# A change to a kernel

A Trainium2 kernel in raw Bass. Each change is traced through the code before it is run; then its result is given, and at the end why.

## The inputs

The reference program's inputs, by name, type and shape:

~~~text
x: float32 [16, 512, 128]
adj: float32 [512, 512]
L0_gnn_alpha_train: float32 [512]
L0_gnn_w: float32 [128, 128]
L0_gnn_d: float32 [128]
L0_gnn_fc_in_w: float32 [128, 128]
L0_gnn_fc_in_b: float32 [128]
L1_gnn_node_vec1: float32 [512, 10]
L1_gnn_node_vec2: float32 [10, 512]
L1_gnn_W: float32 [896, 128]
L1_gnn_b: float32 [128]
~~~

## The kernel

This version passes the check below. Parts that the changes do not touch are left out, as marked.

~~~python
import concourse.bass as bass
from concourse import mybir
from contextlib import ExitStack
from math import comb
def graph_resnorm_kernel(nc, x, xT, adjP, adjT, alpha, alphaB, wT, dvec, fcw, bin_, nv1T, nv2, W, bout, out):
    F32 = mybir.dt.float32
    F32R = mybir.dt.float32r
    ALU = mybir.AluOpType
    ACT = mybir.ActivationFunctionType
    AX = mybir.AxisListType
    P = nc.NUM_PARTITIONS
    B, N, D = x.shape
    NT = N // P
    GB = 4
    SIZES = (2, 4, 4, 4, 2)
    G = len(SIZES)
    STARTS = [sum(SIZES[:g]) for g in range(G + 1)]
    PLACE = [(g, b) for g in range(G) for b in range(SIZES[g])]
    RANK = nv1T.shape[0]
    STEPS = 8
    DT = 1.0 / STEPS
    EPS = 1e-5
    I3 = J3 = 3
    NP5 = 5
    PW = 3 * D
    NV = 4
    MIX = 3
    STAT = 2
    NORM1 = 3
    NORM2 = 4
    EDGE = GB * D
    FIRST_SLOT = [GB - SIZES[0]] + [0] * (G - 1)
    ctx = ExitStack()
    with ctx:
        def sb(name, shape, dt=F32):
            return ctx.enter_context(nc.sbuf_tensor(name, shape, dt))
        def pb(name, shape, dt=F32):
            return ctx.enter_context(nc.psum_tensor(name, shape, dt))
        def sem(name):
            return ctx.enter_context(nc.semaphore(name))
        def f32(ap):
            return ap.bitcast(F32)
        ident = sb("ident", [P, P])
        identdt = sb("identdt", [P, P])
        TA = [[sb(f"A{k}T_{part}", [P, NT, N], F32R) for part in ("hi", "lo")] for k in (1, 2, 3)]
        RC = [sb(f"R_{part}", [P, I3, J3 * D], F32R) for part in ("hi", "lo")]
        WC = [sb(f"WP_{part}", [P, NP5 * D], F32R) for part in ("hi", "lo")]
        wp = sb("wp", [P, NP5, D])
# ... lines 49 to 51 left out
        bias_c = sb("bias_c", [P, D])
        bmean = sb("bmean", [P, 1])
        g_bias = sb("g_bias", [P, NT, D])
        s1 = sb("s1", [P, NT])
# ... lines 56 to 66 left out
        U = [sb(f"U_{part}", [P, NT, GB * D + NV], F32R) for part in ("hi", "lo")]
# ... lines 68 to 80 left out
        sd = [sb(f"sd{l}", [P, NT, GB]) for l in (1, 2)]
        r2 = sb("r2", [P, NT, GB])
# ... lines 83 to 97 left out
        RF = sb("RF", [P, I3, J3, D])
        bias_sd = RF[:, 0, 0:2, :]
# ... lines 100 to 103 left out
        V = sb("V", [P, NT, I3 * NV])
        Vs = sb("Vs", [P, NT, 2 * NV], F32R)
        KS = 32
# ... lines 107 to 114 left out
        A = late[:, :, :, :].rearrange("p t b d -> p t (b d)")
        AT = Z0[:, :, :, :].rearrange("p t b d -> p t (b d)")
# ... lines 117 to 120 left out
        CU = slots[:, 0:3, :]
        CP = slots[:, 3:STEPS + 4, :]
# ... lines 123 to 156 left out
        z_made, relu_done, zmax_done, zneg_done, z_exp, zrec_done, a_done, coef_done, bias_step = map(
            sem, ("z_made", "relu_done", "zmax_done", "zneg_done", "z_exp", "zrec_done", "a_done", "coef_done",
                  "bias_step"))
# ... lines 160 to 166 left out
        sq1_done, ss1_step, rt1_done, sd1_step = map(sem, ("sq1_done", "ss1_step", "rt1_done", "sd1_step"))
        turn_made, hT_high, hT_low = map(sem, ("turn_made", "hT_high", "hT_low"))
        wide_made, mixed, tail_taken, adapt_sum, part_sum, res_full = map(
            sem, ("wide_made", "mixed", "tail_taken", "adapt_sum", "part_sum", "res_full"))
        sq2_done, ss2_step, rt2_done, nr2_step, out_ready = map(
            sem, ("sq2_done", "ss2_step", "rt2_done", "nr2_step", "out_ready"))
        tail_made, bias_scaled, last_taken, last_sum, last_full, out_last, out_pool = map(
            sem, ("tail_made", "bias_scaled", "last_taken", "last_sum", "last_full", "out_last", "out_pool"))
        stored = [sem(f"stored{i}") for i in range(NT)]
        L = G - 1
        ORDER = [("gate",), ("wT",), ("ATd", 0), ("C1@PE",), ("yf", 0), ("C2@PE",), ("yf", 1), ("splitx@ACT+DVE", 0),
# ... lines 178 to 233 left out
                 ("ss1", 3, 2), ("nr2", 2, 3), ("sq1", 3, 3), ("out", 2, 3), ("ss1", 3, 3), ("y1", 15),
                 ("W", 3, 0, 1), ("R", 14, 2), ("sq2", 3, 0), ("y2", 15), ("W", 3, 1, 0), ("T", 3, 2), ("R", 14, 3),
                 ("sd1", 3, 2), ("W", 3, 1, 1), ("ss2", 3, 0), ("sq2", 3, 1), ("R", 15, 0), ("R", 15, 1),
                 ("nr2", 3, 0), ("out@ACT+SP", 3, 0), ("ss2@DVE", 3, 1), ("out@DVE", 3, 0), ("W", 3, 2, 0),
                 ("ss2@ACT", 3, 1), ("out@SP", 3, 1), ("R@PE+DVE", 15, 2), ("sd1@DVE", 3, 3), ("T", 3, 3),
                 ("R@ACT", 15, 2), ("R", 15, 3), ("W", 3, 2, 1), ("nr2", 3, 1), ("sq2", 3, 2), ("out@ACT+DVE", 3, 1),
                 ("sd1@ACT", 3, 3), ("O1@PE+DVE", 4, 0), ("W@ACT+POOL", 3, 3, 0), ("O1@ACT+POOL", 4, 0), ("O1", 4, 1),
                 ("ss2", 3, 2), ("W@PE+DVE", 3, 3, 0), ("O1", 4, 2), ("nr2", 3, 2), ("O1", 4, 3), ("W", 3, 3, 1),
                 ("sq1", 4, 0), ("sq2", 3, 3), ("O2", 4, 0), ("O2", 4, 1), ("ss1@DVE", 4, 0), ("T", 4, 0),
                 ("ss1@ACT", 4, 0), ("sq1", 4, 1), ("out@SP", 3, 2), ("sd1@DVE", 4, 0), ("O2", 4, 2),
                 ("ss1@DVE", 4, 1), ("T", 4, 1), ("ss1@ACT", 4, 1), ("sd1@ACT", 4, 0), ("out@ACT", 3, 2),
                 ("sq1", 4, 2), ("ss2", 3, 3), ("out@DVE", 3, 2), ("sd1@DVE", 4, 1), ("O2", 4, 3), ("T", 4, 2),
                 ("ss1", 4, 2), ("sd1@ACT", 4, 1), ("nr2", 3, 3), ("sq1", 4, 3), ("W", 4, 0, 0), ("sd1", 4, 2),
                 ("out@ACT+SP", 3, 3), ("T@PE", 4, 3), ("W", 4, 1, 0), ("ss1@DVE", 4, 3), ("ss2@DVE", 4, 0),
                 ("T@ACT+DVE", 4, 3), ("out@DVE", 3, 3), ("sq2", 4, 0), ("ss1@ACT", 4, 3), ("sd1@DVE", 4, 3),
                 ("W", 4, 2, 0), ("ss2@ACT", 4, 0), ("sq2", 4, 1), ("sd1@ACT", 4, 3), ("ss2@DVE", 4, 1), ("WA", 4, 3),
                 ("W", 4, 3, 0), ("ss2@ACT", 4, 1), ("sq2", 4, 2), ("ss2", 4, 2), ("sq2", 4, 3), ("ss2", 4, 3),
                 ("nr2", 4, 2), ("out", 4, 0), ("out", 4, 1), ("out", 4, 2), ("nr2", 4, 3), ("out", 4, 3)]
        def places(*names):
            mine = [(name.partition("@"), index) for name, *index in ORDER]
            return {(stage, *index): i for i, (stage, index) in enumerate(
                (stage, index) for (stage, _, only), index in mine
                if stage in names and (not only or "PE" in only.split("+")))}
        left_at = places("y1", "y2", "O1", "O2")
        y_at = places("y1", "y2")
        w_at = places("W")
        last_left = left[left_at[("O2", L, 3)] % 2][:, :].rearrange("p (t c) -> p t c", t=2)
        last_parts = Z1[:, 0:2, 0:2, :]
        free_left = left[left_at[("O2", L, 2)] % 2]
        MIX_BANKS = [(wide, tail[:, :].rearrange("p (t c) -> p t c", t=2)),
                     (right_pair, free_left[:, :].rearrange("p (t c) -> p t c", t=2))]
        def mix_set(g, u):
            return u % 2 if g == L else 0
        def mix_before(g, u, at):
            return at - 1 if g == L and u else at
        CP_READY = {p: 1 if p == 1 else 2 if p == 2 else 3 if p < 5 else 4 for p in range(1, STEPS)}
        def places_of(g, u):
            return {(u % 2, 0), (u % 2, 1)} if SIZES[g] == GB else {(u // 2, u % 2)}
        def unit(tile, g, u):
            return tile[:, u % 2, :, :] if SIZES[g] == GB else tile[:, u // 2, 2 * (u % 2):2 * (u % 2) + 2, :]
        def own_place(g, u):
            return g == L and u >= 2
        def hT_unit(part, g, u):
            if own_place(g, u):
                return yT[0][part][:, 0, (u - 2) * 2 * D:(u - 1) * 2 * D].rearrange("p (b d) -> p b d", b=2)
            return unit(hT[part], g, u)
        def turn_of(g, u):
            return left[left_at[("O2", L, 3)] % 2] if last_unit(g, u) else turn
        def res_unit(g, u):
            return Z1[:, u, 0:2, :] if own_place(g, u) else unit(res, g, u)
        def out_unit(g, u):
            return Z1[:, u, 0:2, :] if own_place(g, u) else unit(outb, g, u)
        def scaled_part(u):
            return Z0[:, u - 1, 0:2, :]
        def earlier(q):
            mine = places_of(*divmod(q, NT))
            if own_place(*divmod(q, NT)):
                return None
            return max((o for o in range(q) if places_of(*divmod(o, NT)) & mine), default=None)
        def slots_of(g):
            return slice(FIRST_SLOT[g], FIRST_SLOT[g] + SIZES[g])
        def columns_of(g):
            return slice(FIRST_SLOT[g] * D, (FIRST_SLOT[g] + SIZES[g]) * D + (0 if g else NV))
        def scaled_by_act(g, u):
            return g == L and u in ()
        def last_unit(g, u):
            return (g, u) == (L, NT - 1)
        def flat(tile):
            return tile.rearrange("p b d -> p (b d)")
        def three(pe, bank, weights, moving, first, last):
            pe.matmul(bank, weights[0], moving[0], start=first, stop=False)
            pe.matmul(bank, weights[0], moving[1], start=False, stop=False)
            return pe.matmul(bank, weights[1], moving[0], start=False, stop=last)
        def split_done(engine, n):
            engine.wait_ge(xs_low if n >= 2 else xd_low, n - 1 if n >= 2 else n + 1)
        def run(engine, stages):
            for name, *index in ORDER:
                stage, _, only = name.partition("@")
                if stage in stages and (not only or engine in only.split("+")):
                    stages[stage](*index)
# ... lines 314 to 318 left out
        def _(sp):
            def load_x(n):
                if n >= GB:
                    split_done(sp, n - GB)
                sp.dma_start(x_in[:, n % GB, :], x_v[:, n:n + 1, :].squeeze(1)).then_inc(x_loaded[n % GB], 16)
            def load_xT(n):
                if n >= GB:
                    sp.wait_ge(xts_low, n - GB + 1)
                sp.dma_start(xt_in[:, n % GB, :], xT_v[:, n:n + 1, :].squeeze(1)).then_inc(xt_loaded[n % GB], 16)
            def load(t):
                sp.dma_start(AT[:, t, :], adjT[t:t + 1, :, :].squeeze(0)).then_inc(adjT_loaded[t], 16)
            load(0)
            sp.dma_start(alpha_in[:, :], alpha.rearrange("(p t) -> p t", t=NT)).then_inc(alpha_loaded, 16)
            sp.dma_start(dcol[:, 0:1], dvec.rearrange("(p a) -> p a", a=1)).then_inc(d_loaded, 16)
            for t in range(1, NT):
                load(t)
            load_x(1)
            for t in range(NT):
                sp.dma_start(A[:, t, :], adjP[t:t + 1, :, :].squeeze(0)).then_inc(adj_loaded[t], 16)
            sp.dma_start(fcw_in[:, :], fcw).then_inc(fcw_loaded, 16)
            sp.dma_start(b_in[:, :], bin_.rearrange("(p a) -> p a", a=1)).then_inc(b_loaded, 16)
            sp.dma_start(gi_row[:, :], alphaB).then_inc(row_loaded, 16)
            load_xT(0)
            load_xT(1)
            sp.wait_ge(nv_zeroed, 2)
            for part in range(3):
                rows = slice(KS * part, KS * part + RANK)
                sp.dma_start(nv_in[0][rows, :], nv1T).then_inc(nv_loaded, 16)
                sp.dma_start(nv_in[1][rows, :], nv2).then_inc(nv_loaded, 16)
            for n in (2, 3):
                load_x(n)
                load_xT(n)
            w_rows = W.rearrange("(m d) e -> d m e", d=D)
            sp.dma_start(wp[:, 0:3, :], w_rows[:, 0:3, :]).then_inc(wp_loaded, 16)
            sp.wait_ge(cp_made, 1)
            sp.dma_start(wp_more[:, :, :], w_rows[:, 3:5, :]).then_inc(wp_loaded, 16)
            sp.dma_start(wp[:, 3:5, :], w_rows[:, 5:7, :]).then_inc(wp_loaded, 16)
            sp.dma_start(bias_in[:, :], bout).then_inc(bout_loaded, 16)
            def next_x(n):
                if n - 2 + GB < B and n >= 2:
                    load_x(n - 2 + GB)
            def next_xT(n):
                if n - 1 + GB < B and n >= 1:
                    load_xT(n - 1 + GB)
            def store(g, u):
                q = NT * g + u
                if (g, u) == (L, 1):
                    sp.wait_ge(out_pool, 1)
                else:
                    sp.wait_ge(out_ready, q + 1 if q < NT * L + 2 else q)
                if last_unit(g, u):
                    sp.wait_ge(out_last, 1)
                sp.dma_start(out_v[:, STARTS[g]:STARTS[g + 1], u, :],
                             out_unit(g, u)).then_inc(stored[q % NT], 16)
            run("SP", {"splitx": next_x, "splitxT": next_xT, "out": store})
            for n in range(B - 2, B):
                if n + GB < B:
                    load_x(n + GB)
            for i in range(NT):
                sp.wait_ge(stored[i], 16 * G)
        @block.scalar
        def _(act):
# ... lines 381 to 384 left out
            def c1_copy():
                act.wait_ge(cp_made, 1)
                nc.scalar.activation(C1_SLOTS, turn[:, 0:2 * D].rearrange("p (k d) -> p k d", k=2),
                                     ACT.Copy).then_inc(cp_copied, 1)
            def c2_copy():
                act.wait_ge(cp_made, 2)
                nc.scalar.activation(C2_SLOTS, turn[:, 2 * D:4 * D].rearrange("p (k d) -> p k d", k=2),
                                     ACT.Copy).then_inc(cp_copied, 1)
            def c34_copy():
                act.wait_ge(cp_made, 3)
                nc.scalar.activation(CU[:, 2, :], turn[:, 2 * D:3 * D], ACT.Copy)
                nc.scalar.activation(CP[:, 3:5, :].rearrange("p k d -> p (k d)"), turn[:, 0:2 * D],
                                     ACT.Copy).then_inc(cp_copied, 1)
            def c58_copy():
                act.wait_ge(cp_made, 4)
                nc.scalar.activation(CP[:, 5:9, :].rearrange("p k d -> p (k d)"), tail[:, :],
                                     ACT.Copy).then_inc(cp_copied, 1)
            def at_split(t):
                act.wait_ge(at_ready, t + 1)
                nc.scalar.activation(TA[0][0][:, t, :], AT[:, t, :], ACT.Copy).then_inc(at_high, 1)
            def row_part():
                act.wait_ge(row_loaded, 16)
                nc.scalar.activation(gi_row[:, :], gi_row[:, :], ACT.Exp, scale=-1.0).then_inc(row_exp, 1)
            def nv_part():
                act.wait_ge(nv_loaded, 96)
                for i in range(2):
                    nc.scalar.activation(nv_s[i], nv_in[i], ACT.Copy).then_inc(nv_high, 1)
            def a_scale(t):
                act.wait_ge(adj_loaded[t], 16)
                act.wait_ge(gate_step, 5)
                nc.scalar.activation(A[:, t, :], A[:, t, :], ACT.Copy, scale=gcol[:, t:t + 1],
                                     accum_out=gs1[:, t:t + 1]).then_inc(a_scaled, 1)
            def a_high_part(t):
                act.wait_ge(a_ready, t + 1)
                nc.scalar.activation(As[0][:, t, :], A[:, t, :], ACT.Copy).then_inc(a_high, 1)
            def power_high(k, mt, bank):
                act.wait_ge(p_made, NT * (k - 2) + mt + 1)
                nc.scalar.activation(TA[k - 1][0][:, mt, :], bank, ACT.Copy,
                                     scale=gcol[:, mt:mt + 1] if k == 3 else 1.0).then_inc(p_high, 1)
            def power2(mt):
                power_high(2, mt, A2_BANKS[mt])
            def power3(mt):
                power_high(3, mt, wide[:, mt % 2, :])
            def r_high():
                act.wait_ge(r_level, STEPS + 3)
                nc.scalar.activation(RC[0][:, :, :], RF[:, :, :, :].rearrange("p i j d -> p i (j d)"),
                                     ACT.Copy).then_inc(rc_high, 1)
            def soft_exp(t):
                act.wait_ge(zneg_done, t + 1)
                if t:
                    act.wait_ge(a_done, t)
                nc.scalar.activation(prob[:, 0, :], relu[:, :], ACT.Exp, bias=zneg[:, t:t + 1],
                                     accum_out=zsum[:, t:t + 1]).then_inc(z_exp, 1)
            def soft_norm(t):
                act.wait_ge(zrec_done, t + 1)
                nc.scalar.activation(prob[:, 1, :], prob[:, 0, :], ACT.Copy, scale=zrec[:, t:t + 1],
                                     accum_out=a1[:, t:t + 1]).then_inc(a_done, 1)
            def wp_high():
                act.wait_ge(wp_mean, 3)
                nc.scalar.activation(WC[0][:, :], wp[:, :, :].rearrange("p m d -> p (m d)"),
                                     ACT.Copy).then_inc(wc_high, 1)
            def split_x(n):
                act.wait_ge(x_loaded[n % GB], 16 * (n // GB) + 16)
                if n >= 2:
                    act.wait_ge(left_made, left_at[("y2", n - 2)] + 1)
                nc.scalar.activation(xs[0][:, n % 2, :, :].rearrange("p t d -> p (t d)"), x_in[:, n % GB, :],
                                     ACT.Copy).then_inc(xs_high, 1)
            def split_xT(n):
                act.wait_ge(xts_scaled, n + 1)
                if n >= 2:
                    act.wait_ge(right_made, NT * (n - 1))
                nc.scalar.activation(yT[0][0][:, n % 2, :], xt_in[:, n % GB, :], ACT.Copy).then_inc(xts_high, 1)
            def y_high(i):
                def stage(n):
                    act.wait_ge(left_made, left_at[(f"y{i}", n)] + 1)
                    nc.scalar.activation(yT[i][0][:, n % 2, :], left[left_at[(f"y{i}", n)] % 2][:, :],
                                         ACT.Copy).then_inc(yT_high, 1)
                return stage
            def inner(n, t):
                g, b = PLACE[n]
                act.wait_ge(right_made, NT * n + t + 1)
                if (g > 1 and b == 0 or g == 1 and b == FIRST_SLOT[0]) and t == 0:
                    act.wait_ge(left_drained, left_at[("O1", g - 1, NT - 1)] + 1)
                b += FIRST_SLOT[g]
                bank = right[t % 2]
                nc.scalar.activation(Z2[0][:, t, b * D:(b + 1) * D], bank[:, 2 * D:3 * D], ACT.Copy)
                nc.scalar.activation(Z1[:, t, b, :], bank[:, D:2 * D], ACT.Copy).then_inc(right_copied, 1)
            def outer1(g, t):
                act.wait_ge(left_drained, left_at[("O1", g, t)] + 1)
                if g:
                    act.wait_ge(left_made, left_at[("O2", g - 1, NT - 1)] + 1)
                z = slots_of(g)
                nc.scalar.activation(U[0][:, t, z.start * D:z.stop * D], flat(Z1[:, t, z, :]),
                                     ACT.Copy).then_inc(u_high, 1)
            def square1(g, u):
                q = NT * g + u
# ... lines 481 to 496 left out
            def root1(g, u):
                act.wait_ge(ss1_step, STAT * (NT * g + u + 1))
                nc.scalar.activation(root[0][:, u, 0:SIZES[g]], var[0][:, u, 0:SIZES[g]], ACT.Sqrt).then_inc(rt1_done, 1)
            def turned(g, u):
                q = NT * g + u
                act.wait_ge(turn_made, q + 1)
                if earlier(q) is not None:
                    gb, ub = divmod(earlier(q), NT)
                    act.wait_ge(wide_made, w_at[("W", gb, ub, SIZES[gb] // 2 - 1)] + 1)
                nb = SIZES[g]
                nc.scalar.activation(flat(hT_unit(0, g, u)), turn_of(g, u)[:, 0:nb * D], ACT.Copy).then_inc(hT_high, 1)
            def mix(g, u, half):
                at = w_at[("W", g, u, half)]
                if last_unit(g, u):
                    return
                act.wait_ge(wide_made, at + 1)
                if at:
                    act.wait_ge(res_full, mix_before(g, u, at))
                tail_v, parts = MIX_BANKS[mix_set(g, u)][1], adapt[mix_set(g, u)]
                for m, factor in enumerate((a1, a2)):
                    last = nc.scalar.activation(parts[:, m, :, :], tail_v[:, :, m * D:(m + 1) * D],
                                                ACT.Copy, scale=factor[:, u:u + 1])
                if scaled_by_act(g, u):
                    last = nc.scalar.activation(scaled_part(u), MIX_BANKS[mix_set(g, u)][0][:, :, D:2 * D],
                                                ACT.Copy, scale=s1[:, u:u + 1])
                last.then_inc(tail_taken, 1)
            def mix_early(g, u):
                act.wait_ge(tail_made, 1)
                for m, factor in enumerate((a1, a2)):
                    nc.scalar.activation(last_parts[:, m, :, :], last_left[:, :, m * D:(m + 1) * D],
                                         ACT.Copy, scale=factor[:, u:u + 1]).then_inc(last_taken, 1)
            def deviation1(g, u):
                if last_unit(g, u):
                    act.wait_ge(bias_step, 3)
                    act.wait_ge(sd1_step, NORM1 * NT * G)
                    for b in range(SIZES[g]):
                        last = nc.scalar.activation(bias_sd[:, b, :], bias_c[:, :], ACT.Copy,
                                                    scale=sd[0][:, u, b:b + 1])
                    last.then_inc(bias_scaled, 1)
            def square2(g, u):
                q = NT * g + u
                nb = SIZES[g]
                if last_unit(g, u):
                    act.wait_ge(last_full, 1)
                else:
                    act.wait_ge(res_full, w_at[("W", g, u, nb // 2 - 1)] + 1)
                if g == L:
                    if u == 0:
                        act.wait_ge(ss2_step, STAT * (q - 1) + 1)
                    for b in range(nb):
                        last = nc.scalar.activation(sq[:, 1, b, :], res_unit(g, u)[:, b, :], ACT.Square,
                                                    scale=(4 * D) ** -0.5, accum_out=ss[1][:, u, b:b + 1])
                    last.then_inc(sq2_done, 1)
                    return
                if q:
                    act.wait_ge(ss2_step, STAT * (q - 1) + 1)
                nc.scalar.activation(sq[:, 1, 0:nb, :], res_unit(g, u), ACT.Square).then_inc(sq2_done, 1)
            def root2(g, u):
                act.wait_ge(ss2_step, STAT * (NT * g + u + 1))
                nc.scalar.activation(root[1][:, u, 0:SIZES[g]], var[1][:, u, 0:SIZES[g]], ACT.Sqrt,
                                     scale=1.0 / (4 * D) if g < L else 1.0).then_inc(rt2_done, 1)
            def scale2(g, u):
                if (g, u) == (L, 1):
                    return
                q = NT * g + u
                act.wait_ge(nr2_step, NORM2 * (q + 1))
                o = earlier(q)
                if o is not None:
                    act.wait_ge(stored[o % NT], 16 * (o // NT + 1))
                for b in range(1 if last_unit(g, u) else SIZES[g]):
                    last = nc.scalar.activation(out_unit(g, u)[:, b, :], res_unit(g, u)[:, b, :], ACT.Copy,
                                                scale=r2[:, u, b:b + 1])
                last.then_inc(out_ready, 1)
            run("ACT", {"AT": at_split, "row": row_part, "nv": nv_part, "As": a_scale, "Ah": a_high_part, "A2e": power2, "RC": r_high,
                 "C1": c1_copy, "C2": c2_copy, "C34": c34_copy, "C58": c58_copy,
                 "A3": power3, "softe": soft_exp, "softn": soft_norm, "wp": wp_high, "splitx": split_x, "splitxT": split_xT,
                 "y1": y_high(1), "y2": y_high(2), "R": inner, "O1": outer1, "sq1": square1, "ss1": root1,
                 "T": turned, "W": mix, "WA": mix_early, "sd1": deviation1, "sq2": square2, "ss2": root2, "out": scale2})
        @block.gpsimd
        def _(pool):
            nc.gpsimd.memset(ident[:, :], 0.0).then_inc(ident_step, 1)
            pool.wait_ge(ident_step, 1)
            nc.gpsimd.affine_select(out=ident[:, :], in_=ident[:, :], compare_op=ALU.not_equal, fill=1.0,
                                    base=0, pattern=[[-1, P]], channel_multiplier=1).then_inc(ident_step, 1)
            for k in range(STEPS + 1):
                last = nc.gpsimd.memset(binom[:, k:k + 1], float(comb(STEPS, k)))
            last.then_inc(binom_set, 1)
            for tile in nv_in:
                nc.gpsimd.memset(tile, 0.0).then_inc(nv_zeroed, 1)
            def a_split(t):
                pool.wait_ge(a_high, t + 1)
                nc.gpsimd.tensor_tensor(As[1][:, t, :], A[:, t, :], f32(As[0][:, t, :]),
                                        ALU.subtract).then_inc(a_low, 1)
            def wp_add():
                pool.wait_ge(wp_loaded, 48)
                pool.wait_ge(ident_step, 2)
                nc.gpsimd.tensor_tensor(wp[:, 0, :], wp[:, 0, :], ident[:, :], ALU.add).then_inc(wp_step, 1)
                nc.gpsimd.tensor_tensor(wp[:, 1:3, :], wp[:, 1:3, :], wp_more[:, :, :], ALU.add).then_inc(wp_step, 1)
            def wp_low():
                pool.wait_ge(wc_high, 1)
                nc.gpsimd.tensor_tensor(WC[1][:, :], wp[:, :, :].rearrange("p m d -> p (m d)"),
                                        f32(WC[0][:, :]), ALU.subtract).then_inc(wc_low, 1)
            def split_x(n):
                if n < 2:
                    return
                pool.wait_ge(xs_high, n + 1)
                nc.gpsimd.tensor_tensor(xs[1][:, n % 2, :, :].rearrange("p t d -> p (t d)"), x_in[:, n % GB, :],
                                        f32(xs[0][:, n % 2, :, :].rearrange("p t d -> p (t d)")),
                                        ALU.subtract).then_inc(xs_low, 1)
            def split_xT(n):
                xt = xt_in[:, n % GB, :]
                pool.wait_ge(xt_loaded[n % GB], 16 * (n // GB) + 16)
                if n == 0:
                    pool.wait_ge(row_ready, 1)
                nc.gpsimd.tensor_tensor(xt, xt, gi_row[:, :], ALU.mult).then_inc(xts_scaled, 1)
                pool.wait_ge(xts_high, n + 1)
                nc.gpsimd.tensor_tensor(yT[0][1][:, n % 2, :], xt_in[:, n % GB, :], f32(yT[0][0][:, n % 2, :]),
                                        ALU.subtract).then_inc(xts_low, 1)
            def outer1(g, t):
                pool.wait_ge(u_high, NT * g + t + 1)
                z = slots_of(g)
                columns = slice(z.start * D, z.stop * D)
                nc.gpsimd.tensor_tensor(U[1][:, t, columns], flat(Z1[:, t, z, :]), f32(U[0][:, t, columns]),
                                        ALU.subtract).then_inc(u_low, 1)
            def base(t):
                pool.wait_ge(gb_done, 1)
                pool.wait_ge(base_made, NT * (STARTS[2] - 1) + t + 1)
                nc.gpsimd.tensor_tensor(
                    Z0[:, t, :, :], Z0[:, t, :, :],
                    g_bias[:, t, :].unsqueeze(1).to_broadcast([P, GB, D]), ALU.add).then_inc(base_full, 1)
            def h_bias(u):
                pool.wait_ge(gb_done, 1)
                pool.wait_ge(left_drained, left_at[("O2", 0, u)] + 1)
                hu = unit(h, 0, u)
                nc.gpsimd.tensor_tensor(
                    hu, hu, g_bias[:, u, :].unsqueeze(1).to_broadcast([P, SIZES[0], D]), ALU.add).then_inc(h_full, 1)
            def mix(g, u, half):
                if last_unit(g, u):
                    return
                at = w_at[("W", g, u, half)]
                r = res_unit(g, u)[:, 2 * half:2 * half + 2, :]
                pool.wait_ge(tail_taken, at + 1)
                parts = adapt[mix_set(g, u)]
                nc.gpsimd.tensor_tensor(parts[:, 0, :, :], parts[:, 0, :, :], parts[:, 1, :, :],
                                        ALU.add).then_inc(adapt_sum, 1)
                pool.wait_ge(adapt_sum, at + 1)
                if scaled_by_act(g, u):
                    nc.gpsimd.tensor_tensor(parts[:, 0, :, :], parts[:, 0, :, :], scaled_part(u),
                                            ALU.add).then_inc(part_sum, 1)
                    pool.wait_ge(part_sum, u)
                pool.wait_ge(mixed, MIX * (at + 1))
                nc.gpsimd.tensor_tensor(r, r, parts[:, 0, :, :], ALU.add).then_inc(res_full, 1)
            def mix_early(g, u):
                pool.wait_ge(bias_scaled, 1)
                pool.wait_ge(last_taken, 1)
                nc.gpsimd.tensor_tensor(last_parts[:, 0, :, :], last_parts[:, 0, :, :], bias_sd,
                                        ALU.add).then_inc(last_sum, 1)
                pool.wait_ge(last_sum, 1)
                pool.wait_ge(last_taken, 2)
                nc.gpsimd.tensor_tensor(last_parts[:, 0, :, :], last_parts[:, 0, :, :], last_parts[:, 1, :, :],
                                        ALU.add).then_inc(last_sum, 1)
            def scale2(g, u):
                if (g, u) == (L, 1):
                    pool.wait_ge(nr2_step, NORM2 * (NT * L + 3))
                    o = earlier(NT * g + u)
                    pool.wait_ge(stored[o % NT], 16 * (o // NT + 1))
                    for b in range(SIZES[g]):
                        last = nc.gpsimd.tensor_scalar(out_unit(g, u)[:, b, :], res_unit(g, u)[:, b, :],
                                                       r2[:, u, b:b + 1], None, ALU.mult)
                    last.then_inc(out_pool, 1)
            run("POOL", {"Ah": a_split, "W": mix, "WA": mix_early, "out": scale2, "wpa": wp_add, "wp": wp_low, "splitx": split_x,
                 "splitxT": split_xT, "O1": outer1, "base": base, "hb": h_bias})
        @block.vector
        def _(dve):
            v = nc.vector
            v.memset(idle, 0.0).then_inc(idle_set, 1)
            dve.wait_ge(ident_step, 2)
            v.tensor_scalar(CP[:, 0, :], ident[:, :], -1.0 / D, None, ALU.add).then_inc(r_level, 1)
            dve.wait_ge(r_level, 1)
            v.tensor_scalar(identdt[:, :], CP[:, 0, :], DT, None, ALU.mult).then_inc(r_level, 1)
            v.memset(Qc[:, :, :], 0.0).then_inc(q_scaled, 1)
            dve.wait_ge(gate_exp, 1)
            v.tensor_scalar(gi[:, :], esum[:, :, 0], 1.0, 2.0 / DT, ALU.add, ALU.mult).then_inc(gate_step, 1)
            dve.wait_ge(gate_step, 1)
            v.tensor_scalar(cog[:, :], gi[:, :], 1.0 - DT, -1.0, ALU.mult, ALU.add).then_inc(gate_step, 1)
            def at_diagonal(t):
                dve.wait_ge(adjT_loaded[t], 16)
                if t == 0:
                    dve.wait_ge(gate_step, 2)
                v.scalar_tensor_tensor(AT[:, t, t * P:(t + 1) * P], ident[:, :], cog[:, t:t + 1],
                                       AT[:, t, t * P:(t + 1) * P], ALU.mult, ALU.add).then_inc(at_ready, 1)
            def at_split(t):
                dve.wait_ge(at_high, t + 1)
                v.tensor_tensor(TA[0][1][:, t, :], AT[:, t, :], f32(TA[0][0][:, t, :]),
                                ALU.subtract).then_inc(at_low, 1)
            def split_x(n):
                if n < 2:
                    dve.wait_ge(xs_high, n + 1)
                    v.tensor_tensor(xs[1][:, n, :, :].rearrange("p t d -> p (t d)"), x_in[:, n, :],
                                    f32(xs[0][:, n, :, :].rearrange("p t d -> p (t d)")),
                                    ALU.subtract).then_inc(xd_low, 1)
            def gate():
                v.reciprocal(gcol[:, :], gi[:, :]).then_inc(gate_step, 1)
                v.tensor_tensor(gi2[:, :], gi[:, :], gi[:, :], ALU.mult).then_inc(gate_step, 1)
                dve.wait_ge(gate_step, 4)
                v.tensor_scalar(ccol[:, :], gcol[:, :], -1.0, 1.0 - DT, ALU.mult, ALU.add).then_inc(gate_step, 1)
                v.tensor_scalar(epsg[:, :], gi2[:, :], EPS / 4, None, ALU.mult).then_inc(gate_step, 1)
            def wT_part():
                dve.wait_ge(w_loaded, 16)
# ... lines 706 to 708 left out
                dve.wait_ge(d_step, 1)
                v.tensor_scalar(wTmean[:, :], wTmean[:, :], -1.0 / D, None, ALU.mult).then_inc(d_step, 1)
                dve.wait_ge(d_step, 3)
                v.tensor_scalar(wT_in[:, 1, :], wT_in[:, 0, :], wTmean[:, 0:1], None, ALU.add)
                v.tensor_scalar(wTs[:, :], wT_in[:, 0, :], dcol[:, 1:2], DT, ALU.mult, ALU.mult).then_inc(d_step, 1)
            def nv_part():
                for i, part in ((0, 2), (1, 1)):
                    dve.wait_ge(nv_high, i + 1)
                    rows = slice(KS * part, KS * part + KS)
                    v.tensor_tensor(nv_s[i][rows, :], nv_in[i][rows, :], f32(nv_s[i][rows, :]),
                                    ALU.subtract).then_inc(nv_low, 1)
            def row_part():
                dve.wait_ge(row_exp, 1)
                v.tensor_scalar(gi_row[:, :], gi_row[:, :], 1.0, 2.0 / DT, ALU.add, ALU.mult).then_inc(row_ready, 1)
            def a_split(t):
                dve.wait_ge(a_scaled, t + 1)
                v.scalar_tensor_tensor(A[:, t, t * P:(t + 1) * P], ident[:, :], ccol[:, t:t + 1],
                                       A[:, t, t * P:(t + 1) * P], ALU.mult, ALU.add).then_inc(a_ready, 1)
            def power_low(k, mt, bank):
                dve.wait_ge(p_high, NT * (k - 2) + mt + 1)
                high, low = (part[:, mt, :] for part in TA[k - 1])
                if k == 3:
                    v.scalar_tensor_tensor(low, bank, gcol[:, mt:mt + 1], f32(high), ALU.mult,
                                           ALU.subtract).then_inc(p_low, 1)
                else:
                    v.tensor_tensor(low, bank, f32(high), ALU.subtract).then_inc(p_low, 1)
            def power2(mt):
                power_low(2, mt, A2_BANKS[mt])
# ... lines 737 to 765 left out
            def r_low():
                dve.wait_ge(rc_high, 1)
                v.tensor_tensor(RC[1][:, :, :], RF[:, :, :, :].rearrange("p i j d -> p i (j d)"),
                                f32(RC[0][:, :, :]), ALU.subtract).then_inc(rc_low, 1)
# ... lines 770 to 786 left out
            def vec():
                dve.wait_ge(v_made, 1)
                v.tensor_copy(Vrow0, wide[0:2 * NV, 0, :]).then_inc(v_rows, 1)
# ... lines 790 to 799 left out
            def vecT():
                dve.wait_ge(q_turned, 1)
                v.tensor_copy(Qrow[:, :], turn[0:I3 * NV, 0:D]).then_inc(q_copied, 1)
                dve.wait_ge(v_turned, 1)
                v.tensor_copy(Vrow, wide[0:I3 * NV, 1, :]).then_inc(v_copied, 1)
            def bias_part():
                made = wide[:, 1, :].rearrange("p (t d) -> p t d", t=NT)
                dve.wait_ge(gb_made, 1)
                v.tensor_copy(g_bias[:, :, :], made).then_inc(gb_done, 1)
            def soft(t):
                dve.wait_ge(z_made, t + 1)
                if t >= 1:
                    dve.wait_ge(z_exp, t)
                v.tensor_scalar(relu[:, :], tail[:, :], 0.0, None, ALU.max).then_inc(relu_done, 1)
                dve.wait_ge(relu_done, t + 1)
                v.tensor_reduce(zmax[:, t:t + 1], relu[:, :], AX.X, ALU.max).then_inc(zmax_done, 1)
                dve.wait_ge(zmax_done, t + 1)
                v.tensor_scalar(zneg[:, t:t + 1], zmax[:, t:t + 1], -1.0, None, ALU.mult).then_inc(zneg_done, 1)
            def soft_root(t):
                dve.wait_ge(z_exp, t + 1)
                v.reciprocal(zrec[:, t:t + 1], zsum[:, t:t + 1]).then_inc(zrec_done, 1)
# ... lines 821 to 834 left out
            def coef():
                dve.wait_ge(a_done, NT)
                v.tensor_tensor(a2[:, :], a1[:, :], a1[:, :], ALU.mult).then_inc(coef_done, 1)
            def y_low(i):
                def stage(n):
                    dve.wait_ge(yT_high, y_at[(f"y{i}", n)] + 1)
                    v.tensor_tensor(yT[i][1][:, n % 2, :], left[left_at[(f"y{i}", n)] % 2][:, :],
                                    f32(yT[i][0][:, n % 2, :]), ALU.subtract).then_inc(left_drained, 1)
                return stage
# ... lines 844 to 886 left out
            def sum1(g, u):
                q, nb = NT * g + u, SIZES[g]
                dve.wait_ge(sq1_done, q + 1)
                if g < L:
                    v.tensor_reduce(ss[0][:, u, 0:nb], sq[:, 0, 0:nb, :], AX.X, ALU.add).then_inc(ss1_step, 1)
                    dve.wait_ge(ss1_step, STAT * q + 1)
                v.tensor_scalar(var[0][:, u, 0:nb], ss[0][:, u, 0:nb], 1.0 / (4 * D), epsg[:, u:u + 1],
                                ALU.mult, ALU.add).then_inc(ss1_step, 1 if g < L else STAT)
            def deviation1(g, u):
                q, nb = NT * g + u, SIZES[g]
                at, step = (slice(None), u, slice(0, nb)), NORM1 * q
                dve.wait_ge(rt1_done, q + 1)
                v.reciprocal(inv[0][at], root[0][at]).then_inc(sd1_step, 1)
                dve.wait_ge(sd1_step, step + 1)
                if g == L:
                    for b in range(nb):
                        one = (slice(None), u, slice(b, b + 1))
                        last = v.scalar_tensor_tensor(sd[0][one], var[0][one], inv[0][one], root[0][one],
                                                      ALU.mult, ALU.add)
                    last.then_inc(sd1_step, 2)
                    return
                v.tensor_tensor(quo[0][at], var[0][at], inv[0][at], ALU.mult).then_inc(sd1_step, 1)
                dve.wait_ge(sd1_step, step + 2)
                v.tensor_tensor(sd[0][at], quo[0][at], root[0][at], ALU.add).then_inc(sd1_step, 1)
            def turned(g, u):
                dve.wait_ge(hT_high, NT * g + u + 1)
                nb = SIZES[g]
                v.tensor_tensor(flat(hT_unit(1, g, u)), turn_of(g, u)[:, 0:nb * D],
                                f32(flat(hT_unit(0, g, u))), ALU.subtract).then_inc(hT_low, 1)
            def mix(g, u, half):
                q, at = NT * g + u, w_at[("W", g, u, half)]
                r = res_unit(g, u)[:, 2 * half:2 * half + 2, :]
                pair = MIX_BANKS[mix_set(g, u)][0]
                if at == 0:
                    dve.wait_ge(bias_step, 3)
                    dve.wait_ge(coef_done, 1)
                if earlier(q) is not None and half == 0:
                    dve.wait_ge(out_ready, earlier(q) + 1)
                if half == 0:
                    dve.wait_ge(sd1_step, NORM1 * (q + 1))
                if last_unit(g, u):
                    dve.wait_ge(last_sum, 2)
                dve.wait_ge(wide_made, at + 1)
                if last_unit(g, u):
                    v.scalar_tensor_tensor(r, pair[:, :, D:2 * D], s1[:, u:u + 1], last_parts[:, 0, :, :],
                                           ALU.mult, ALU.add).then_inc(mixed, 1)
                    dve.wait_ge(mixed, MIX * at + 1)
                    v.scalar_tensor_tensor(r, pair[:, :, 2 * D:3 * D], s2[:, u:u + 1], r,
                                           ALU.mult, ALU.add).then_inc(mixed, 1)
                    dve.wait_ge(mixed, MIX * at + 2)
                    v.tensor_tensor(r, pair[:, :, 0:D], r, ALU.add).then_inc(last_full, 1)
                    return
                for t in range(2):
                    b = 2 * half + t
                    last = v.scalar_tensor_tensor(res_unit(g, u)[:, b, :], bias_c[:, :], sd[0][:, u, b:b + 1],
                                                  pair[:, t, 0:D], ALU.mult, ALU.add)
                last.then_inc(mixed, 1)
                dve.wait_ge(mixed, MIX * at + 1)
                if scaled_by_act(g, u):
                    v.scalar_tensor_tensor(r, pair[:, :, 2 * D:3 * D], s2[:, u:u + 1], r,
                                           ALU.mult, ALU.add).then_inc(mixed, 2)
                    return
                v.scalar_tensor_tensor(r, pair[:, :, D:2 * D], s1[:, u:u + 1], r,
                                       ALU.mult, ALU.add).then_inc(mixed, 1)
                dve.wait_ge(mixed, MIX * at + 2)
                v.scalar_tensor_tensor(r, pair[:, :, 2 * D:3 * D], s2[:, u:u + 1], r,
                                       ALU.mult, ALU.add).then_inc(mixed, 1)
            def sum2(g, u):
                q, nb = NT * g + u, SIZES[g]
# ... lines 956 to 964 left out
            def norm2(g, u):
# ... lines 966 to 969 left out
                dve.wait_ge(rt2_done, q + 1)
                v.reciprocal(inv[1][at], root[1][at]).then_inc(nr2_step, 1)
                dve.wait_ge(nr2_step, step + 1)
                if last_unit(g, u):
                    for b in range(nb):
                        one = (slice(None), u, slice(b, b + 1))
                        last = v.scalar_tensor_tensor(sd[1][one], var[1][one], inv[1][one], root[1][one],
                                                      ALU.mult, ALU.add)
                    last.then_inc(nr2_step, 2)
                else:
                    v.scalar_tensor_tensor(quo[1][at], var[1][at], 1.0 / (4 * D) if g < L else 1.0, inv[1][at],
                                           ALU.mult, ALU.mult).then_inc(nr2_step, 1)
                    dve.wait_ge(nr2_step, step + 2)
                    v.tensor_tensor(sd[1][at], quo[1][at], root[1][at], ALU.add).then_inc(nr2_step, 1)
                dve.wait_ge(nr2_step, step + 3)
                v.reciprocal(r2[at], sd[1][at]).then_inc(nr2_step, 9 if (g, u) == (L, 2) else 1)
            def scale2(g, u):
                if last_unit(g, u):
                    dve.wait_ge(nr2_step, NORM2 * NT * G)
                    for b in range(1, SIZES[g]):
                        last = v.tensor_scalar(out_unit(g, u)[:, b, :], res_unit(g, u)[:, b, :], r2[:, u, b:b + 1],
                                               None, ALU.mult)
                    last.then_inc(out_last, 1)
# ... lines 993 to 1001 left out
            def c1():
                pe.wait_ge(d_step, 4)
                pe.matmul(turn[:, 0:2 * D], wTs[:, :], wT_in[:, :, :].rearrange("p k d -> p (k d)"),
                          start=True, stop=True).then_inc(cp_made, 1)
            def c2():
                pe.wait_ge(cp_copied, 1)
                pe.matmul(turn[:, 2 * D:4 * D], CU[:, 0, :], C1_SLOTS, start=True, stop=True).then_inc(cp_made, 1)
            def c34():
                pe.wait_ge(cp_copied, 2)
                pe.matmul(turn[:, 2 * D:3 * D], CU[:, 1, :], CU[:, 1, :], start=True, stop=True)
                pe.matmul(turn[:, 0:2 * D], CU[:, 1, :], CP[:, 1:3, :].rearrange("p k d -> p (k d)"),
                          start=True, stop=True).then_inc(cp_made, 1)
            def c58():
                pe.wait_ge(cp_copied, 3)
                pe.matmul(tail[:, :], CU[:, 2, :], CP[:, 1:5, :].rearrange("p k d -> p (k d)"),
                          start=True, stop=True).then_inc(cp_made, 1)
# ... lines 1018 to 1030 left out
            def power2(kt):
                pe.wait_ge(a_low, kt + 1)
                for mt in range(NT):
                    last = three(pe, A2_BANKS[mt], [a[:, kt, mt * P:(mt + 1) * P] for a in As],
                                 [a[:, kt, :] for a in TA[0]], kt == 0, kt == NT - 1)
                    if kt == NT - 1:
                        last.then_inc(p_made, 1)
# ... lines 1038 to 1048 left out
            def vec():
                pe.wait_ge(v_init, 5)
                pe.wait_ge(p_low, NT + 3)
                for kt in range(NT):
                    pe.matmul(wide[0:2 * NV, 0, :], Vs[:, kt, :], TA[0][0][:, kt, :], start=kt == 0, stop=False)
                    last = pe.matmul(wide[0:NV, 0, :], Vs[:, kt, 0:NV], TA[0][1][:, kt, :],
                                     start=False, stop=kt == NT - 1)
                last.then_inc(v_made, 1)
            def vec_back():
                pe.wait_ge(v_rows, 1)
                for t in range(NT):
                    o = 256 + NV * t
                    last = pe.matmul(turn[:, o:o + NV], Vrow0[:, t * P:(t + 1) * P], fold[:, :], start=True, stop=True)
                last.then_inc(v_back, 1)
# ... lines 1063 to 1071 left out
            def bias_part():
                pe.wait_ge(q_copied, 1)
                pe.wait_ge(v_copied, 1)
                for t in range(NT):
                    last = pe.matmul(wide[:, 1, t * D:(t + 1) * D], Vrow[:, t * P:(t + 1) * P], Qrow[:, :],
                                     start=True, stop=True)
                last.then_inc(gb_made, 1)
            def soft(t):
                if t == 0:
                    pe.wait_ge(nv_low, 2)
                    pe.wait_ge(r_level, STEPS + 3)
                else:
                    pe.wait_ge(relu_done, t)
                pe.matmul(tail[:, :], nv_s[0][:, t * P:(t + 1) * P], nv_s[1], start=True, stop=True).then_inc(z_made, 1)
            def left_free(stage):
                if left_at[stage] >= 2:
                    pe.wait_ge(left_drained, left_at[stage] - 1)
# ... lines 1089 to 1195 left out
                def main(t):
                    return three(pe, pair[:, t, 0:PW], weights[t], [a[:, 0:PW] for a in WC], True, True)
                def adaptive(t):
                    return three(pe, tail_v[:, t, :], weights[t], [a[:, PW:NP5 * D] for a in WC], True, True)
# ... lines 1200 to 1207 left out
            def mix_early(g, u):
                pe.wait_ge(hT_low, NT * g + u + 1)
                for t in range(2):
                    last = three(pe, last_left[:, t, :], [hT_unit(part, g, u)[:, t, :] for part in range(2)],
                                 [a[:, PW:NP5 * D] for a in WC], True, True)
                last.then_inc(tail_made, 1)
# ... lines 1214 to 1217 left out
def kernel(x, adj, L0_gnn_alpha_train, L0_gnn_w, L0_gnn_d, L0_gnn_fc_in_w, L0_gnn_fc_in_b,
# ... lines 1219 to 1222 left out
    B, N, D = x.shape
    T = 4
    P = N // T
# ... lines 1226 to 1246 left out
    for name, a in arrays.items():
        a = np.ascontiguousarray(a)
        feeds[f"in_{name}"] = a
        args.append(nc.dram_tensor(f"in_{name}", a.shape, mybir.dt.from_np(a.dtype), kind="ExternalInput").ap())
    args.append(nc.dram_tensor("out", (B, N, D), mybir.dt.float32, kind="ExternalOutput").ap())
# ... lines 1252 to 1255 left out
~~~

## The check

Each version is built for the chip and then run in the instruction-level simulator with its race detector on. The run must end, and the outputs must be finite and agree with the reference within bounds. A version can fail by a data race, a semaphore race, a deadlock, NaN or inf, wrong values, a read of memory that it has not written, or a refusal by the build. The simulator fills memory that was never written with NaN and refuses most reads of bytes that still belong to an earlier tile.

## Change 1, to the kernel above

~~~diff
--- before.py
+++ after.py
@@ -246,9 +246,10 @@
                  ("ss1", 4, 2), ("sd1@ACT", 4, 1), ("nr2", 3, 3), ("sq1", 4, 3), ("W", 4, 0, 0), ("sd1", 4, 2),
                  ("out@ACT+SP", 3, 3), ("T@PE", 4, 3), ("W", 4, 1, 0), ("ss1@DVE", 4, 3), ("ss2@DVE", 4, 0),
                  ("T@ACT+DVE", 4, 3), ("out@DVE", 3, 3), ("sq2", 4, 0), ("ss1@ACT", 4, 3), ("sd1@DVE", 4, 3),
-                 ("W", 4, 2, 0), ("ss2@ACT", 4, 0), ("sq2", 4, 1), ("sd1@ACT", 4, 3), ("ss2@DVE", 4, 1), ("WA", 4, 3),
-                 ("W", 4, 3, 0), ("ss2@ACT", 4, 1), ("sq2", 4, 2), ("ss2", 4, 2), ("sq2", 4, 3), ("ss2", 4, 3),
-                 ("nr2", 4, 2), ("out", 4, 0), ("out", 4, 1), ("out", 4, 2), ("nr2", 4, 3), ("out", 4, 3)]
+                 ("W", 4, 2, 0), ("ss2@ACT", 4, 0), ("sq2", 4, 1), ("sd1@ACT", 4, 3), ("ss2@DVE", 4, 1),
+                 ("bias", 4, 3), ("WA", 4, 3), ("W", 4, 3, 0), ("ss2@ACT", 4, 1), ("sq2", 4, 2), ("ss2", 4, 2),
+                 ("sq2", 4, 3), ("ss2", 4, 3), ("nr2", 4, 2), ("out", 4, 0), ("scale", 4, 1), ("out", 4, 1),
+                 ("out", 4, 2), ("nr2", 4, 3), ("out", 4, 3)]
         def places(*names):
             mine = [(name.partition("@"), index) for name, *index in ORDER]
             return {(stage, *index): i for i, (stage, index) in enumerate(
@@ -523,16 +524,9 @@
             def mix_early(g, u):
                 act.wait_ge(tail_made, 1)
                 for m, factor in enumerate((a1, a2)):
-                    nc.scalar.activation(last_parts[:, m, :, :], last_left[:, :, m * D:(m + 1) * D],
-                                         ACT.Copy, scale=factor[:, u:u + 1]).then_inc(last_taken, 1)
-            def deviation1(g, u):
-                if last_unit(g, u):
-                    act.wait_ge(bias_step, 3)
-                    act.wait_ge(sd1_step, NORM1 * NT * G)
-                    for b in range(SIZES[g]):
-                        last = nc.scalar.activation(bias_sd[:, b, :], bias_c[:, :], ACT.Copy,
-                                                    scale=sd[0][:, u, b:b + 1])
-                    last.then_inc(bias_scaled, 1)
+                    last = nc.scalar.activation(last_parts[:, m, :, :], last_left[:, :, m * D:(m + 1) * D],
+                                                ACT.Copy, scale=factor[:, u:u + 1])
+                last.then_inc(last_taken, 1)
             def square2(g, u):
                 q = NT * g + u
                 nb = SIZES[g]
@@ -571,7 +565,7 @@
                  "C1": c1_copy, "C2": c2_copy, "C34": c34_copy, "C58": c58_copy,
                  "A3": power3, "softe": soft_exp, "softn": soft_norm, "wp": wp_high, "splitx": split_x, "splitxT": split_xT,
                  "y1": y_high(1), "y2": y_high(2), "R": inner, "O1": outer1, "sq1": square1, "ss1": root1,
-                 "T": turned, "W": mix, "WA": mix_early, "sd1": deviation1, "sq2": square2, "ss2": root2, "out": scale2})
+                 "T": turned, "W": mix, "WA": mix_early, "sq2": square2, "ss2": root2, "out": scale2})
         @block.gpsimd
         def _(pool):
             nc.gpsimd.memset(ident[:, :], 0.0).then_inc(ident_step, 1)
@@ -647,24 +641,25 @@
                 pool.wait_ge(mixed, MIX * (at + 1))
                 nc.gpsimd.tensor_tensor(r, r, parts[:, 0, :, :], ALU.add).then_inc(res_full, 1)
             def mix_early(g, u):
-                pool.wait_ge(bias_scaled, 1)
                 pool.wait_ge(last_taken, 1)
-                nc.gpsimd.tensor_tensor(last_parts[:, 0, :, :], last_parts[:, 0, :, :], bias_sd,
-                                        ALU.add).then_inc(last_sum, 1)
-                pool.wait_ge(last_sum, 1)
-                pool.wait_ge(last_taken, 2)
                 nc.gpsimd.tensor_tensor(last_parts[:, 0, :, :], last_parts[:, 0, :, :], last_parts[:, 1, :, :],
                                         ALU.add).then_inc(last_sum, 1)
-            def scale2(g, u):
-                if (g, u) == (L, 1):
-                    pool.wait_ge(nr2_step, NORM2 * (NT * L + 3))
-                    o = earlier(NT * g + u)
-                    pool.wait_ge(stored[o % NT], 16 * (o // NT + 1))
-                    for b in range(SIZES[g]):
-                        last = nc.gpsimd.tensor_scalar(out_unit(g, u)[:, b, :], res_unit(g, u)[:, b, :],
-                                                       r2[:, u, b:b + 1], None, ALU.mult)
-                    last.then_inc(out_pool, 1)
-            run("POOL", {"Ah": a_split, "W": mix, "WA": mix_early, "out": scale2, "wpa": wp_add, "wp": wp_low, "splitx": split_x,
+            def bias_last(g, u):
+                pool.wait_ge(bias_step, 3)
+                pool.wait_ge(sd1_step, NORM1 * NT * G)
+                for b in range(SIZES[g]):
+                    last = nc.gpsimd.tensor_scalar(bias_sd[:, b, :], bias_c[:, :], sd[0][:, u, b:b + 1],
+                                                   None, ALU.mult)
+                last.then_inc(bias_scaled, 1)
+            def scale_one(g, u):
+                pool.wait_ge(nr2_step, NORM2 * (NT * L + 3))
+                o = earlier(NT * g + u)
+                pool.wait_ge(stored[o % NT], 16 * (o // NT + 1))
+                for b in range(SIZES[g]):
+                    last = nc.gpsimd.tensor_scalar(out_unit(g, u)[:, b, :], res_unit(g, u)[:, b, :],
+                                                   r2[:, u, b:b + 1], None, ALU.mult)
+                last.then_inc(out_pool, 1)
+            run("POOL", {"Ah": a_split, "W": mix, "WA": mix_early, "bias": bias_last, "scale": scale_one, "wpa": wp_add, "wp": wp_low, "splitx": split_x,
                  "splitxT": split_xT, "O1": outer1, "base": base, "hb": h_bias})
         @block.vector
         def _(dve):
@@ -925,16 +920,19 @@
                 if half == 0:
                     dve.wait_ge(sd1_step, NORM1 * (q + 1))
                 if last_unit(g, u):
-                    dve.wait_ge(last_sum, 2)
+                    dve.wait_ge(bias_scaled, 1)
                 dve.wait_ge(wide_made, at + 1)
                 if last_unit(g, u):
-                    v.scalar_tensor_tensor(r, pair[:, :, D:2 * D], s1[:, u:u + 1], last_parts[:, 0, :, :],
+                    v.scalar_tensor_tensor(r, pair[:, :, D:2 * D], s1[:, u:u + 1], bias_sd,
                                            ALU.mult, ALU.add).then_inc(mixed, 1)
                     dve.wait_ge(mixed, MIX * at + 1)
                     v.scalar_tensor_tensor(r, pair[:, :, 2 * D:3 * D], s2[:, u:u + 1], r,
                                            ALU.mult, ALU.add).then_inc(mixed, 1)
                     dve.wait_ge(mixed, MIX * at + 2)
-                    v.tensor_tensor(r, pair[:, :, 0:D], r, ALU.add).then_inc(last_full, 1)
+                    v.tensor_tensor(r, pair[:, :, 0:D], r, ALU.add).then_inc(mixed, 1)
+                    dve.wait_ge(mixed, MIX * at + 3)
+                    dve.wait_ge(last_sum, 1)
+                    v.tensor_tensor(r, r, last_parts[:, 0, :, :], ALU.add).then_inc(last_full, 1)
                     return
                 for t in range(2):
                     b = 2 * half + t
~~~

### Trace

1. The hunks, in order.
- ORDER: `("bias", 4, 3)` is added before `("WA", 4, 3)`, and `("scale", 4, 1)` before `("out", 4, 1)`.
- ACT `mix_early`: one `last_taken` increment, after both copies, instead of two.
- ACT `deviation1` and its "sd1" key are removed, with its waits on `bias_step` and `sd1_step`.
- POOL: `mix_early` keeps one add, so `last_sum` ends at 1. `bias_last` writes `bias_sd` (in `RF`) and raises `bias_scaled`. `scale_one` replaces `scale2`.
- DVE `mix`, last unit: it waits on `bias_scaled`, starts from `bias_sd`, raises `mixed` a third time, waits for `last_sum` 1, adds `last_parts[:, 0]`, then raises `last_full`.

2. Do the new ORDER entries shift an index? `places` enumerates only entries whose stage is in `names`, and the printed calls name y1, y2, O1, O2 and W. "bias" and "scale" therefore renumber nothing in `left_at`, `y_at` or `w_at`. SP, ACT and POOL print their `run` dictionaries. The PE and DVE dictionaries, and part of ORDER, are left out, so whether another stage there already uses the key "bias" cannot be read. No conclusion is drawn from that.

3. Who writes `bias_sd`, and after what? POOL waits `sd1_step` >= NORM1 * NT * G = 3 * 4 * 5 = 60. DVE reaches 57 after unit (4,2); for (4,3) the reciprocal gives 58 and the last `scalar_tensor_tensor` adds 2, giving 60. VectorE is a strict FIFO queue by the Trainium skill's PSUM page, and the increment sits on the last of the two `sd[0]` writes, so both scalars are present. `bias_c` is covered by `bias_step` >= 3. The bytes are `RF[:, 0, 0:2, :]`, shape [P, 2, D], and each trip b = 0, 1 fills one [P, D] row.

4. Can POOL overwrite `RF` too early, now that ACT no longer writes it? `r_high` reads `RF` on ACT and raises `rc_high`; `r_low` on DVE waits for that and reads `RF`. Both precede DVE's deviation of (4,3), whose last write brings `sd1_step` to 60. That deviation also waits `rt1_done` >= 20, raised by ACT's root of (4,3), so ACT's earlier work is behind it as well. The wait on 60 orders the overwrite.

5. Are the POOL operands legal? `tensor_scalar(bias_sd[:, b, :], bias_c[:, :], sd[0][:, u, b:b + 1], None, ALU.mult)` has the form of the `r2` scaling that POOL already ran. `RF`, `bias_c` and `sd` all come from `sb`, so no PSUM operand reaches GpSimd. The two trips are independent; each Q7 core finishes its share of the first before the second, so the increment on the second covers both.

6. ACT `mix_early`: does losing the `sd1_step` wait expose `last_parts` = `Z1[:, 0:2, 0:2, :]`? ACT still waits `tail_made` 1. PE raises it after `hT_low` >= 20, which DVE raises in `turned(4, 3)`, placed after its O2 stages. POOL's earlier reads of `Z1` in `outer1` raise `u_low`; its PE consumer is in left-out lines. The kept wait on `tail_made`, which PE raises behind that consumer, carries that order, so it is no weaker than it was. The two copies fill m = 0 and m = 1, and ScalarE is strict FIFO, so `last_taken` = 1 after the second means both are written.

7. POOL `mix_early` waits `last_taken` >= 1 and adds slot 1 to slot 0. Its predecessors on the queue write `bias_sd`, which this add does not read, so no wait between Q7 cores is missing. The deleted `last_sum` wait guarded an add that is also gone. No printed wait asks for `last_taken` 2 or `last_sum` 2 any longer; PE's `mix` is partly left out.

8. DVE counts. The W halves number 4 for group 0, 24 for groups 1 to 3, and 4 for group 4, so the last `at` is 31. Unit (4,2) has `at` 30 and leaves `mixed` at 93. For the first unit, `at` 0, the values are 1, 2, 3 as before. In the last unit the three writes of `r` make 94, 95 and 96, and the waits are 94, 95 and `MIX * at + 3` = 96. Each in-place read of `r` follows a wait on the preceding write, as VectorE needs. The fourth instruction waits 96 and `last_sum` 1 before reading `last_parts[:, 0]`. Only it raises `last_full`, so ACT's `square2` sees the finished sum.

9. Shapes and places: `r` is `Z1[:, 3, 0:2, :]`, disjoint from `last_parts` in rows 0 and 1; `bias_sd` is [P, 2, D] like `r`. Could `r` be written before older readers of `Z1[:, 3]` finish? POOL's `outer1(4, 3)` waits for ACT's copy through `u_high` and precedes `bias_last` on POOL; DVE waits `bias_scaled`. Closed. Each PSUM instruction has one PSUM input.

10. A bank conflict from the looser order? DVE may now read `pair` while ACT still reads `last_left`. Set 3 % 2 = 1 makes `pair` the `right_pair` tile, and `last_left` is one of `left`. PE's write of `right_pair` is behind `wide_made` >= 32. Different PSUM tensors, so no shared access arises.

11. A cycle? POOL's order is W(4,2,0), bias, WA, W(4,3,0) returning, scale. Bias needs DVE's deviation of (4,3), earlier on DVE than W(4,2,0). WA needs ACT's WA, then PE's, then `hT_low` 20, also earlier on DVE. ACT's stages before WA need DVE's `ss2@DVE` of (4,0) and POOL's W(4,1,0), all ahead. DVE's last W then gets `bias_scaled` and `last_sum`. `scale_one` waits `nr2_step` >= 4 * 19 = 76, which comes after `last_full`; POOL has already finished WA by then. SP still waits `out_pool` 1, raised once. The chain ends.

12. Values: `s1`, `s2`, main, bias and adaptive terms each enter once; only fp32 summation order changes.

13. Forecast: the version should pass. The riskiest new access is DVE reading `bias_sd` that POOL wrote, closed by `dve.wait_ge(bias_scaled, 1)`, with POOL's own write closed by `pool.wait_ge(sd1_step, NORM1 * NT * G)`. The remaining doubt is the unseen stage dictionaries and PE's `mix`.

Verdict before the run: it passes the check (chance of passing: 86 in 100).

### Result

The version passed the check.

## Why change 1 passed

A near version deadlocked:

~~~text
DeadlockException: Deadlock detected!
simulate(): machine quiescent with 11 timeline(s) still parked — deadlock:
  Core 0: DVE is stuck at I-2812 (EventSemaphore, just before kernel.py:927): bias_scaled (Sem216) is 0 and must be >= 1. Nothing found on this core adds to it.
  Core 0: ACT is stuck at I-1130 (Activation, kernel.py:549): ss2_step (Sem211) is 36 and must be >= 38. DVE I-2822 (TensorScalarPtr, kernel.py:957) would add 2, but comes 7 instructions after I-2812, where DVE is stuck; 1 more instruction would add to it.
[cut]
~~~

From that version to this one:

~~~diff
--- before.py
+++ after.py
@@ -247,7 +247,8 @@
                  ("out@ACT+SP", 3, 3), ("T@PE", 4, 3), ("W", 4, 1, 0), ("ss1@DVE", 4, 3), ("ss2@DVE", 4, 0),
                  ("T@ACT+DVE", 4, 3), ("out@DVE", 3, 3), ("sq2", 4, 0), ("ss1@ACT", 4, 3), ("sd1@DVE", 4, 3),
-                 ("W", 4, 2, 0), ("ss2@ACT", 4, 0), ("sq2", 4, 1), ("sd1@ACT", 4, 3), ("ss2@DVE", 4, 1), ("WA", 4, 3),
-                 ("W", 4, 3, 0), ("ss2@ACT", 4, 1), ("sq2", 4, 2), ("ss2", 4, 2), ("sq2", 4, 3), ("ss2", 4, 3),
-                 ("nr2", 4, 2), ("out", 4, 0), ("out", 4, 1), ("out", 4, 2), ("nr2", 4, 3), ("out", 4, 3)]
+                 ("W", 4, 2, 0), ("ss2@ACT", 4, 0), ("sq2", 4, 1), ("sd1@ACT", 4, 3), ("ss2@DVE", 4, 1),
+                 ("bias", 4, 3), ("WA", 4, 3), ("W", 4, 3, 0), ("ss2@ACT", 4, 1), ("sq2", 4, 2), ("ss2", 4, 2),
+                 ("sq2", 4, 3), ("ss2", 4, 3), ("nr2", 4, 2), ("out", 4, 0), ("scale", 4, 1), ("out", 4, 1),
+                 ("out", 4, 2), ("nr2", 4, 3), ("out", 4, 3)]
         def places(*names):
             mine = [(name.partition("@"), index) for name, *index in ORDER]
@@ -644,22 +645,20 @@
                 nc.gpsimd.tensor_tensor(last_parts[:, 0, :, :], last_parts[:, 0, :, :], last_parts[:, 1, :, :],
                                         ALU.add).then_inc(last_sum, 1)
-            def deviation1(g, u):
-                if last_unit(g, u):
-                    pool.wait_ge(bias_step, 3)
-                    pool.wait_ge(sd1_step, NORM1 * NT * G)
-                    for b in range(SIZES[g]):
-                        last = nc.gpsimd.tensor_scalar(bias_sd[:, b, :], bias_c[:, :], sd[0][:, u, b:b + 1],
-                                                       None, ALU.mult)
-                    last.then_inc(bias_scaled, 1)
-            def scale2(g, u):
-                if (g, u) == (L, 1):
-                    pool.wait_ge(nr2_step, NORM2 * (NT * L + 3))
-                    o = earlier(NT * g + u)
-                    pool.wait_ge(stored[o % NT], 16 * (o // NT + 1))
-                    for b in range(SIZES[g]):
-                        last = nc.gpsimd.tensor_scalar(out_unit(g, u)[:, b, :], res_unit(g, u)[:, b, :],
-                                                       r2[:, u, b:b + 1], None, ALU.mult)
-                    last.then_inc(out_pool, 1)
-            run("POOL", {"Ah": a_split, "W": mix, "WA": mix_early, "sd1": deviation1, "out": scale2, "wpa": wp_add, "wp": wp_low, "splitx": split_x,
+            def bias_last(g, u):
+                pool.wait_ge(bias_step, 3)
+                pool.wait_ge(sd1_step, NORM1 * NT * G)
+                for b in range(SIZES[g]):
+                    last = nc.gpsimd.tensor_scalar(bias_sd[:, b, :], bias_c[:, :], sd[0][:, u, b:b + 1],
+                                                   None, ALU.mult)
+                last.then_inc(bias_scaled, 1)
+            def scale_one(g, u):
+                pool.wait_ge(nr2_step, NORM2 * (NT * L + 3))
+                o = earlier(NT * g + u)
+                pool.wait_ge(stored[o % NT], 16 * (o // NT + 1))
+                for b in range(SIZES[g]):
+                    last = nc.gpsimd.tensor_scalar(out_unit(g, u)[:, b, :], res_unit(g, u)[:, b, :],
+                                                   r2[:, u, b:b + 1], None, ALU.mult)
+                last.then_inc(out_pool, 1)
+            run("POOL", {"Ah": a_split, "W": mix, "WA": mix_early, "bias": bias_last, "scale": scale_one, "wpa": wp_add, "wp": wp_low, "splitx": split_x,
                  "splitxT": split_xT, "O1": outer1, "base": base, "hb": h_bias})
         @block.vector
~~~

The place most likely to break is the moved producer of `bias_scaled`. ACT's `deviation1` is gone, and DVE's last mix waits `dve.wait_ge(bias_scaled, 1)`. POOL must therefore really issue that producer. The rule is in the code: `run` calls a stage only where `stage in stages and (not only or engine in only.split("+"))`.

The near version hung `deviation1` on POOL's key "sd1". For the last unit, ORDER holds only `("sd1@DVE", 4, 3)` and `("sd1@ACT", 4, 3)`, so the filter drops it on POOL. The untagged `("sd1", 4, 2)` does reach POOL, but `if last_unit(g, u)` makes it empty. Hence the message: `bias_scaled` is 0, and "Nothing found on this core adds to it". ACT's stop follows. Its wait for `ss2_step` 38 is STAT * 19, for unit (4,2), and DVE would raise that only after the stuck instruction.

Here the untagged `("bias", 4, 3)` with `"bias": bias_last` passes the filter. It stands after `("sd1@DVE", 4, 3)` and before `("W", 4, 3, 0)`. `pool.wait_ge(sd1_step, NORM1 * NT * G)` is 3 * 4 * 5 = 60, which DVE reaches in its deviation of (4,3), ahead of its last mix. `scale_one` has its own untagged entry too, though `("out", 4, 1)` already reached POOL.

On a chip. No chip run of this version is shown, and a pass in the simulator leaves that open.

The trace in hindsight. The forecast was right. Step 11 decided it, by placing bias on POOL before WA and finding its `sd1_step` producer earlier on DVE. It took for granted that the entry reaches POOL: the engine filter in `run`, where the near version failed, was never tested.

Recounted: `sd1_step` 57 then 60, last `at` 31, `mixed` 93 then 94 to 96, `wide_made` 32, and `nr2_step` 76, which the 9 added for (4,2) completes from 64 + 3.

Step 2's doubt about a second "bias" key, step 6's unseen PE reader of U, and the unseen PE `mix` rested on left-out lines. The pass shows that none of them breaks the check.

To carry over. When a semaphore's producer moves to another engine in a kernel driven by a tagged stage list, check that an entry with that stage and those indices passes the new engine's filter, and that its place in that engine's order closes no cycle of waits with its inputs' producers and the waiter's blocking stage.
